# A change to a kernel

A Trainium2 kernel in Tile. Each change is traced through the code before it is run; then its result is given, and at the end why.

## The inputs

The reference program's inputs, by name, type and shape:

~~~text
L0_attn_x: float32 [4, 2048, 256]
L0_attn_w_qkv: float32 [768, 256]
L0_attn_w_out: float32 [256, 256]
L0_ffn_w_router: float32 [8, 256]
L0_ffn_w_gate: float32 [512, 256]
L0_ffn_w_down: float32 [8, 256, 512]
L0_c: float32 [4, 256]
L0_wmod: float32 [256, 1536]
~~~

## The kernel

This version passes the check below.

~~~python
import math
from contextlib import ExitStack
import concourse.bass as bass
import concourse.tile as tile
from concourse import mybir
from concourse.masks import make_identity, make_upper_triangular
from concourse._compat import with_exitstack
F32 = mybir.dt.float32
AF = mybir.ActivationFunctionType
ALU = mybir.AluOpType
AX = mybir.AxisListType
P = 128
NB, L, D = 4, 2048, 256
DH = 16
NE = 8
HID = 512
N = NB * L
CAP = math.ceil(N / NE * 1.25)
G = 512
NT = G // P
GPB = L // G
NH = D // P
HPH = P // DH
NF = HID // P
LN_EPS = 1e-5
DEN_EPS = 1e-6
GATE_EPS = 1e-6
I32 = mybir.dt.int32
SLOTS = NE * CAP
O_SMALL = D + NH * 32
O_CW, O_TOK, O_GB, W = HID, HID + NE, HID + NE + 4, HID + NE + 4 + D
FAR = 65536.0
HB = 3
TPE = CAP // P
BLOCKS = [(0, TPE % 4)] * (TPE % 4 > 0) + [(i, 4) for i in range(TPE % 4, TPE, 4)]
@with_exitstack
def adaln_block(ctx: ExitStack, tc, x, wqkvT, woutT, wrT, wgT, wdT, cT, wmod, out):
    nc = tc.nc
    PSUM = bass.MemoryType.PSUM
    const = ctx.enter_context(tc.tile_pool(name="const", bufs=1))
    ps = ctx.enter_context(tc.tile_pool(name="ps", bufs=3, space=PSUM))
    tokens = ctx.enter_context(ExitStack())
    xpool = tokens.enter_context(tc.tile_pool(name="xpool", bufs=5))
    def bank(name):
        return ps.tile([P, 512], F32, tag="bank", name=name)
    xg = x.rearrange("(g j p) d -> g p j d", p=P, j=NT)
    og = out.rearrange("(g j p) d -> g p j d", p=P, j=NT)
    xs = {}
    def load_x(g):
        xs[g] = xpool.tile([P, NT, D], F32, tag="x", name=f"x_{g}")
        nc.sync.dma_start(xs[g], xg[g])
    ident = const.tile([P, P], F32, name="ident")
    tri = const.tile([P, P], F32, name="tri")
    bd = const.tile([P, 2, DH], F32, name="bd")
    mod32 = const.tile([P, 32], F32, name="mod32")
    ones = const.tile([P, P], F32, name="ones")
    ones_g = const.tile([P, G], F32, name="ones_g")
    hsel = const.tile([P, HPH], F32, name="hsel")
    par = const.tile([P, 2], F32, name="par")
    tri8 = const.tile([P, NE, NE], F32, name="tri8")
    hpick = const.tile([P, NH, 32], F32, name="hpick")
    spread = const.tile([P, NH * HPH, DH], F32, name="spread")
    mhalf = const.tile([P, 2 * NT], F32, name="mhalf")
    vpads = [const.tile([P, NT, D // 32, 3, DH], F32, name=f"vpad{i}") for i in range(2)]
    slots = tc.dram_tile([SLOTS, W], F32, name="slots")
    mod_d = tc.dram_tile([NB, 2, D], F32, name="mod_d")
    free = const.tile([P, O_GB], F32, name="free")
    tok0 = const.tile([P, NT], F32, name="tok0")
    cnt0 = const.tile([P, NE], F32, name="cnt0")
    last_slot = const.tile([P, NE], F32, name="last_slot")
    choice = const.tile([P, 2], F32, name="choice")
    wqkv_sb = const.tile([P, NH, 3 * D], F32, name="wqkv_sb")
    wout_sb = const.tile([P, NH, D], F32, name="wout_sb")
    wr_sb = const.tile([P, NH, NE], F32, name="wr_sb")
    wg_sb = const.tile([P, NH, HID], F32, name="wg_sb")
    wr32 = const.tile([P, NH, 32], F32, name="wr32")
    modc = const.tile([P, 4, NH, NB], F32, name="modc")
    modr = const.tile([P, NB, 2, D], F32, name="modr")
    ps_sc = tokens.enter_context(tc.tile_pool(name="ps_sc", bufs=1, space=PSUM))
    ps_o = tokens.enter_context(tc.tile_pool(name="ps_o", bufs=1, space=PSUM))
    w1 = tokens.enter_context(tc.tile_pool(name="w1", bufs=1))
    w2 = tokens.enter_context(tc.tile_pool(name="w2", bufs=2))
    w4 = tokens.enter_context(tc.tile_pool(name="w4", bufs=4))
    small = tokens.enter_context(tc.tile_pool(name="small", bufs=2))
    setup = ExitStack()
    sp = setup.enter_context(tc.tile_pool(name="setup", bufs=1))
    hrows = []
    def constants_first():
        nc.gpsimd.memset(mhalf, -0.5)
        make_identity(nc, ident)
        nc.gpsimd.memset(free, 0.0)
        nc.gpsimd.memset(free[:, O_TOK : O_TOK + 1], FAR)
    def constants_heads():
        nc.gpsimd.memset(ones_g, 1.0)
        nc.gpsimd.memset(hsel, 1.0)
        nc.gpsimd.affine_select(
            out=hsel, in_=hsel, compare_op=ALU.is_ge, fill=0.0, base=0,
            pattern=[[-DH, HPH]], channel_multiplier=1,
        )
        nc.gpsimd.affine_select(
            out=hsel, in_=hsel, compare_op=ALU.is_ge, fill=0.0, base=DH - 1,
            pattern=[[DH, HPH]], channel_multiplier=-1,
        )
        for q in range(2):
            nc.vector.tensor_reduce(par[:, q : q + 1], hsel[:, q::2], AX.X, ALU.add)
        nc.gpsimd.memset(hpick, 0.0)
        for h in range(NH):
            nc.gpsimd.tensor_copy(hpick[:, h, h * HPH : (h + 1) * HPH], hsel)
    def constants_spread():
        nc.vector.tensor_reduce(mod32, ident.rearrange("p (j e) -> p e j", e=32), AX.X, ALU.add)
        nc.gpsimd.tensor_copy(spread, mod32[:, : NH * HPH].unsqueeze(2).to_broadcast([P, NH * HPH, DH]))
    def constants_last():
        make_upper_triangular(nc, tri, 1.0, diag=True)
        nc.gpsimd.tensor_copy(bd, par.unsqueeze(2).to_broadcast([P, 2, DH]))
        nc.gpsimd.memset(ones, 1.0)
        nc.gpsimd.memset(wr32, 0.0)
        nc.gpsimd.tensor_copy(wr32[:, :, :NE], wr_sb)
        nc.gpsimd.memset(tri8, 1.0)
        nc.gpsimd.affine_select(
            out=tri8, in_=tri8, compare_op=ALU.is_gt, fill=0.0, base=0,
            pattern=[[1, NE], [-1, NE]], channel_multiplier=0,
        )
        nc.gpsimd.iota(
            tok0, pattern=[[P, NT]], base=0, channel_multiplier=1, allow_small_or_imprecise_dtypes=True
        )
        nc.gpsimd.iota(
            last_slot, pattern=[[CAP, NE]], base=CAP - 1, channel_multiplier=0, allow_small_or_imprecise_dtypes=True
        )
        nc.gpsimd.iota(
            choice, pattern=[[1, 2]], base=0, channel_multiplier=0, allow_small_or_imprecise_dtypes=True
        )
        nc.gpsimd.memset(cnt0, 0.0)
        nc.gpsimd.tensor_scalar(cnt0[:1, :], last_slot[:1, :], float(-CAP), None, ALU.add)
    c_sb = sp.tile([P, NH, NB], F32, name="c_sb")
    wmod_sb = sp.tile([P, NH, 6 * D], F32, name="wmod_sb")
    sc = sp.tile([P, NH, NB], F32, name="sc")
    def load_all():
        wm = wmod.rearrange("(k p) m -> p k m", p=P)
        nc.scalar.dma_start(c_sb, cT.rearrange("(k p) b -> p k b", p=P))
        load_x(0)
        nc.scalar.dma_start(wmod_sb[:, :, : 2 * D], wm[:, :, : 2 * D])
        nc.sync.dma_start(wqkv_sb, wqkvT.rearrange("(k p) m -> p k m", p=P))
        nc.scalar.dma_start(wmod_sb[:, :, 2 * D :], wm[:, :, 2 * D :])
        load_x(1)
        nc.scalar.dma_start(wout_sb, woutT.rearrange("(k p) m -> p k m", p=P))
        nc.scalar.dma_start(wr_sb, wrT.rearrange("(k p) m -> p k m", p=P))
        nc.sync.dma_start(wg_sb, wgT.rearrange("(k p) m -> p k m", p=P))
        load_x(2)
    def silu_c():
        th = sp.tile([P, NH, NB], F32, name="th_c")
        nc.scalar.activation(th, c_sb, AF.Tanh, scale=0.5)
        nc.vector.scalar_tensor_tensor(sc, th, 1.0, c_sb, ALU.add, ALU.mult)
        nc.vector.tensor_scalar(sc, sc, 0.5, None, ALU.mult)
    def modulation_columns(which, at):
        pc = bank(f"pc_{at}")
        for i, m in enumerate(which):
            for h in range(NH):
                o = (i * NH + h) * NB
                for k in range(NH):
                    nc.tensor.matmul(
                        pc[:, o : o + NB],
                        wmod_sb[:, k, m * D + h * P : m * D + (h + 1) * P],
                        sc[:, k, :],
                        start=(k == 0),
                        stop=(k == NH - 1),
                    )
        n = NH * NB
        for i in range(2):
            nc.vector.tensor_scalar(
                modc[:, at + i].rearrange("p h b -> p (h b)"), pc[:, i * n : (i + 1) * n], float(i), None, ALU.add
            )
    mod_rows = sp.tile([NB, 2, D], F32, name="mod_rows")
    def row_products(i, pair):
        pg = bank(f"pg_{i}")
        for n, m in enumerate(pair):
            for k in range(NH):
                nc.tensor.matmul(
                    pg[:NB, n * D : (n + 1) * D], sc[:, k, :], wmod_sb[:, k, m * D : (m + 1) * D],
                    start=(k == 0), stop=(k == NH - 1),
                )
        return pg
    def gate_rows(pg):
        sgn = sp.tile([NB, 2 * D], F32, name="sgn")
        neg = sp.tile([NB, 2 * D], F32, name="neg")
        nc.vector.tensor_scalar(sgn, pg[:NB, :], 0.0, 2.0, ALU.is_ge, ALU.mult)
        nc.vector.tensor_scalar(neg, pg[:NB, :], -1.0, 0.25, ALU.mult, ALU.max)
        nc.vector.tensor_tensor(neg, neg, pg[:NB, :], ALU.max)
        nc.vector.scalar_tensor_tensor(
            mod_rows.rearrange("b a d -> b (a d)"), sgn, -1.0, neg, ALU.add, ALU.mult
        )
        nc.sync.dma_start(mod_d, mod_rows)
        for i in range(2):
            for b in range(NB):
                nc.sync.dma_start(modr[:, b, i, :], mod_d[b : b + 1, i, :].to_broadcast([P, D]))
    def token_rows():
        setup.close()
        hpool = tokens.enter_context(tc.tile_pool(name="hpool", bufs=1))
        for i in range(HB):
            hr = hpool.tile([P, NT, W], F32, name=f"hrow{i}")
            nc.gpsimd.memset(hr[:, :, O_TOK:O_GB], 0.0)
            hrows.append(hr)
    def after(later, earlier):
        for e in earlier:
            tc.add_manual_dep(
                later.ins, e.ins.name, mybir.DependencyInfo(mybir.DependencyClass.Sync, mybir.DependencyReason.DATA),
                reason="rows in DRAM",
            )
    def apart(inst, group, join=True):
        tc.declare_no_dep(inst.ins, group=group, query=mybir.DependencyQuery.ANY_SYNC, reason="different rows")
        if join:
            tc.add_to_no_dep_group(group, inst.ins)
    G_ = {}
    def sums(g):
        xn = G_["xna", g] = w1.tile([P, NT, D], F32, tag="xna", name=f"xna_{g}")
        sm = small.tile([P, NT], F32, tag="suma", name=f"suma_{g}")
        for j in range(NT):
            nc.scalar.activation(xn[:, j, :], xs[g][:, j, :], AF.Identity, accum_out=sm[:, j : j + 1])
        nm = G_["nm"] = small.tile([P, 2 * NT], F32, tag="nm", name=f"nm_{g}")
        nc.gpsimd.tensor_scalar(nm[:, NT:], sm, -1.0 / D, None, ALU.mult)
    def second_moments(g):
        nm = G_.setdefault("nm", None)
        if nm is None:
            nm = G_["nm"] = small.tile([P, 2 * NT], F32, tag="nm", name=f"nm2_{g}")
        mv = small.tile([P, NT, 2], F32, tag="mvm", name=f"mvm_{g}")
        for j in range(NT):
            nc.vector.bn_aggr(mv[:, j, :], G_["stm"][:, j, :])
        ve = G_["ve"] = small.tile([P, 2 * NT], F32, tag="ve", name=f"ve_{g}")
        nc.gpsimd.tensor_scalar(ve[:, :NT], mv[:, :, 1], LN_EPS, None, ALU.add)
        nc.gpsimd.tensor_scalar(nm[:, :NT], mv[:, :, 0], -1.0, None, ALU.mult)
    def squares(a):
        xn, nm = G_["xna", a], G_["nm"]
        sq = G_["sq", a] = small.tile([P, NT], F32, tag="sqa", name=f"sqa_{a}")
        for j in range(NT):
            nc.scalar.activation(
                xn[:, j, :], xs[a][:, j, :], AF.Square, bias=nm[:, NT + j : NT + j + 1],
                accum_out=sq[:, j : j + 1],
            )
    def deviations(m, a):
        if a is not None and ("sq", a) not in G_:
            squares(a)
        nm = G_.pop("nm")
        ve = G_.pop("ve", None)
        lo, hi = 0 if m is not None else NT, 2 * NT if a is not None else NT
        if ve is None:
            ve = small.tile([P, 2 * NT], F32, tag="ve", name=f"vea_{a}")
        if a is not None:
            nc.gpsimd.tensor_scalar(ve[:, NT:], G_.pop(("sq", a)), 1.0 / D, LN_EPS, ALU.mult, ALU.add)
        rstd = small.tile([P, 2 * NT], F32, tag="rstd", name=f"rstd_{m}_{a}")
        nc.gpsimd.tensor_tensor(rstd[:, lo:hi], ve[:, lo:hi], mhalf[:, lo:hi], ALU.pow)
        nmr = small.tile([P, 2 * NT], F32, tag="nmr", name=f"nmr_{m}_{a}")
        nc.gpsimd.tensor_tensor(nmr[:, lo:hi], nm[:, lo:hi], rstd[:, lo:hi], ALU.mult)
        G_["ns", "m"] = nmr[:, :NT], rstd[:, :NT]
        G_["ns", "a"] = nmr[:, NT:], rstd[:, NT:]
    def stats(g, j, src):
        if j == 0:
            G_["stm"] = small.tile([P, NT, 6], F32, tag="stm", name=f"stm_{g}")
        nc.vector.bn_stats(G_["stm"][:, j, :], src[:, j, :])
    def spread_of(part, which="m"):
        g, j0, n = part
        st = G_["stm"]
        mv = small.tile([P, NT, 2], F32, tag="mvm", name=f"mvm_{g}_{j0}")
        for j in range(n):
            nc.vector.bn_aggr(mv[:, j, :], st[:, j0 + j, :])
        ve = small.tile([P, NT], F32, tag="vem", name=f"vem_{g}_{j0}")
        nc.gpsimd.tensor_scalar(ve[:, :n], mv[:, :n, 1], LN_EPS, None, ALU.add)
        rstd = small.tile([P, NT], F32, tag="rstdm", name=f"rstdm_{g}_{j0}")
        nc.gpsimd.tensor_tensor(rstd[:, :n], ve[:, :n], mhalf[:, :n], ALU.pow)
        nm = small.tile([P, NT], F32, tag="nmm", name=f"nmm_{g}_{j0}")
        nc.gpsimd.tensor_scalar(nm[:, :n], mv[:, :n, 0], -1.0, None, ALU.mult)
        nmr = small.tile([P, NT], F32, tag="nmrm", name=f"nmrm_{g}_{j0}")
        nc.gpsimd.tensor_tensor(nmr[:, :n], nm[:, :n], rstd[:, :n], ALU.mult)
        G_["ns", which] = nmr, rstd
    def normalise(part, which, src, dst):
        g, j0, n = part
        nmr, rstd = G_.pop(("ns", which))
        for j in range(n):
            nc.scalar.activation(
                dst[:, j0 + j, :], src[:, j0 + j, :], AF.Identity, bias=nmr[:, j : j + 1], scale=rstd[:, j : j + 1]
            )
    def to_features(part, which, m):
        g, j0, n = part
        b = g // GPB
        xn = G_.pop(("xna", g)) if which == "a" else G_["xnm", g]
        hT = w1.tile([P, NH, G], F32, tag=f"hT{which}", name=f"hT{which}_{g}_{j0}", bufs=1 if which == "a" else 2)
        for h in range(NH):
            pt = bank(f"pt{which}_{g}_{h}_{j0}")
            for j in range(n):
                nc.tensor.transpose(pt[:, j * P : (j + 1) * P], xn[:, j0 + j, h * P : (h + 1) * P], ident)
            nc.scalar.activation(
                hT[:, h, : n * P], pt[:, : n * P], AF.Identity,
                bias=modc[:, m, h, b : b + 1], scale=modc[:, m + 1, h, b : b + 1],
            )
        G_[f"hT{which}", g if which == "a" else part] = hT
    def project(g, name, h, o, bufs, later=False):
        if h == 0:
            G_[name, g] = w2.tile([P, NH, G], F32, tag=name, name=f"{name}_{g}", bufs=bufs)
        hT, dst = G_["hTa", g], G_[name, g]
        pq = bank(f"p{name}_{g}_{h}")
        for k in range(NH):
            nc.tensor.matmul(
                pq, wqkv_sb[:, k, o + h * P : o + (h + 1) * P], hT[:, k, :], start=(k == 0), stop=(k == NH - 1)
            )
        ex = w2.tile([P, G], F32, tag="ex", name=f"ex{name}_{g}_{h}")
        nc.scalar.activation(ex, pq, AF.Exp)
        nc.scalar.activation(dst[:, h, :], pq, AF.Relu)
        if later:
            G_["ex", g, h] = ex
            return None
        return nc.vector.scalar_tensor_tensor(dst[:, h, :], ex, 1.0, dst[:, h, :], ALU.min, ALU.add)
    def finish_keys(g):
        for h in range(NH):
            kT, ex = G_["k", g], G_.pop(("ex", g, h))
            nc.vector.scalar_tensor_tensor(kT[:, h, :], ex, 1.0, kT[:, h, :], ALU.min, ALU.add)
    def values(g, j):
        hT, vp = G_["hTa", g], vpads[g % 2]
        pv = bank(f"pv_{g}_{j}")
        for i in range(2):
            for k in range(NH):
                nc.tensor.matmul(
                    pv[:, i * D : (i + 1) * D],
                    hT[:, k, (j + i) * P : (j + i + 1) * P],
                    wqkv_sb[:, k, 2 * D : 3 * D],
                    start=(k == 0),
                    stop=(k == NH - 1),
                )
        for i in range(2):
            nc.scalar.copy(
                vp[:, j + i, :, 0::2, :],
                pv[:, i * D : (i + 1) * D].rearrange("p (a q e) -> p a q e", q=2, e=DH),
            )
    def keys_by_token(g):
        kT = G_["k", g]
        kk = G_["kk", g] = w2.tile([P, NT, NH, P], F32, tag="kk", name=f"kk_{g}")
        for j in range(0, NT, 2):
            pk = bank(f"pk_{g}_{j}")
            for i in range(2):
                for h in range(NH):
                    nc.tensor.transpose(
                        pk[:, (i * NH + h) * P : (i * NH + h + 1) * P],
                        kT[:, h, (j + i) * P : (j + i + 1) * P],
                        ident,
                    )
            inst = nc.scalar.copy(kk[:, j : j + 2].rearrange("p j h s -> p (j h s)"), pk)
        return inst
    def running_keys(g, hs):
        kT = G_["k", g]
        if 0 in hs:
            G_["zc", g] = w2.tile([P, NH, G], F32, tag="zc", name=f"zc_{g}")
            G_["qs", g] = w2.tile([P, NH, G], F32, tag="qs", name=f"qs_{g}")
        zc = G_["zc", g]
        for h in hs:
            nc.vector.tensor_tensor_scan(
                zc[:, h, :], ones_g, kT[:, h, :],
                0.0 if g % GPB == 0 else G_["zc", g - 1][:, h, G - 1 : G],
                ALU.mult, ALU.add,
            )
            nc.gpsimd.tensor_tensor(G_["qs", g][:, h, :], zc[:, h, :], G_["q", g][:, h, :], ALU.mult)
    def denominators(g):
        zq = G_["qs", g]
        pd = bank(f"pd_{g}")[:, :P]
        for h in range(NH):
            for j in range(NT):
                nc.tensor.matmul(
                    pd[32 * j : 32 * j + 32, :], hpick[:, h, :], zq[:, h, j * P : (j + 1) * P],
                    start=(h == 0), stop=(h == NH - 1),
                )
        den = small.tile([P, P], F32, tag="den", name=f"den_{g}")
        nc.vector.tensor_scalar(den, pd, DEN_EPS, None, ALU.max)
        rden = small.tile([P, P], F32, tag="rden", name=f"rden_{g}")
        inst = nc.vector.reciprocal(rden, den)
        G_["rden", g] = rden
        return inst
    def scaled_q(g):
        rden, qT = G_.pop(("rden", g)), G_.pop(("q", g))
        qs = G_["qs", g]
        pr = ps_sc.tile([P, 4, NH, 2, P], F32, tag="psc", name=f"pr_{g}")
        for h in range(NH):
            for j in range(NT):
                nc.tensor.matmul(
                    pr[:, j, h, 0, :],
                    spread[32 * j : 32 * j + 32, h * HPH : (h + 1) * HPH, :].rearrange("p a e -> p (a e)"),
                    rden[32 * j : 32 * j + 32, :],
                    start=True, stop=True,
                )
        for h in range(NH):
            nc.vector.tensor_tensor(
                qs[:, h, :].rearrange("p (j t) -> p j t", t=P), qT[:, h, :].rearrange("p (j t) -> p j t", t=P),
                pr[:, :, h, 0, :], ALU.mult,
            )
    def heads_apart(g, hs=tuple(range(NH))):
        qs = G_["qs", g]
        if 0 in hs:
            G_["qeo", g] = w2.tile([P, NH, 2, G], F32, tag="qeo", name=f"qeo_{g}")
        qeo = G_["qeo", g]
        for h in hs:
            for q in range(2):
                nc.scalar.activation(qeo[:, h, q, :], qs[:, h, :], AF.Copy, scale=par[:, q : q + 1])
    def scores(g, j):
        kT, qeo = G_["k", g], G_["qeo", g]
        cols = slice(j * P, (j + 1) * P)
        psc = ps_sc.tile([P, 4, NH, 2, P], F32, tag="psc", name=f"psc_{g}_{j}")
        for h in range(NH):
            for a in range(4):
                r = 32 * a
                nc.tensor.matmul(
                    psc[:, a, h], kT[r : r + 32, h, cols], qeo[r : r + 32, h, :, cols],
                    start=True, stop=True,
                )
        for m in range(2):
            at = w4.tile([P, 2 * NH * 2, P], F32, tag="at", name=f"at_{g}_{j}_{m}")
            masked = nc.vector.tensor_tensor(
                at,
                psc[:, 2 * m : 2 * m + 2].rearrange("p i h q t -> p (i h q) t"),
                tri.unsqueeze(1).to_broadcast([P, 2 * NH * 2, P]),
                ALU.mult,
            )
            G_["at", g, j, m] = at.rearrange("p (i h q) t -> p i h q t", i=2, h=NH)
        return masked
    def keep_state(g, j):
        both, vp = G_["po"], vpads[g % 2]
        for h in range(NH):
            for a in range(4):
                nc.tensor.matmul(
                    both[32 * a : 32 * a + 32, D + 32 * h : D + 32 * h + 32],
                    G_["kk", g][:, j, h, 32 * a : 32 * a + 32], vp[:, j, h * 4 + a, 0::2, :],
                    start=True, stop=True,
                )
    def take_out(last, g, j):
        lo = 0 if last is not None else D
        hi = D + 32 * NH if g is not None else D
        both = w2.tile([P, D + 32 * NH], F32, tag="both", name=f"both_{g}_{j}")
        nc.scalar.copy(both[:, lo:hi], G_["po"][:, lo:hi])
        if last is not None:
            G_[("oT",) + last] = both[:, :D].rearrange("p (h t) -> p h t", h=NH)
        if g is None:
            return
        add = both[:, D:]
        if g % GPB == 0 and j == 0:
            G_["s_acc"] = add
        elif g % GPB == 0 and j == 1:
            s_acc = w1.tile([P, NH * 32], F32, tag="s_acc", name=f"s_acc_{g}")
            nc.gpsimd.tensor_tensor(s_acc, G_["s_acc"], add, ALU.add)
            G_["s_acc"] = s_acc
        else:
            nc.gpsimd.tensor_tensor(G_["s_acc"], G_["s_acc"], add, ALU.add)
        s_msk = w2.tile([P, NH, 2, DH], F32, tag="s_msk", name=f"s_msk_{g}_{j}")
        nc.gpsimd.tensor_tensor(
            s_msk, G_["s_acc"].rearrange("p (h q e) -> p h q e", h=NH, q=2),
            bd.unsqueeze(1).to_broadcast([P, NH, 2, DH]), ALU.mult,
        )
        G_["s_new"] = s_msk
    def out_bank(name):
        G_["po"] = ps_o.tile([P, 512], F32, tag="po", name=name)
    def from_state(g, j):
        out_bank(f"po_{g}_{j}")
        po = G_["po"]
        if g % GPB == 0 and j == 0:
            return
        for h in range(NH):
            for a in range(4):
                r = slice(32 * a, 32 * a + 32)
                nc.tensor.matmul(
                    po[r, h * P : (h + 1) * P], G_["s_old"][r, h].rearrange("p q e -> p (q e)"),
                    G_["qs", g][r, h, j * P : (j + 1) * P],
                    start=(h == 0), stop=False,
                )
    def attend(g, j):
        po, vp = G_["po"], vpads[g % 2]
        att = [G_.pop(("at", g, j, m)) for m in range(2)]
        first = g % GPB == 0 and j == 0
        for h in range(NH):
            for q in range(2):
                for a in range(4):
                    nc.tensor.matmul(
                        po[32 * a : 32 * a + 32, h * P : (h + 1) * P],
                        vp[:, j, h * 4 + a, q : q + 2, :],
                        att[a // 2][:, a % 2, h, q, :],
                        start=(first and q == 0),
                        stop=(q == 1 and (first or h == NH - 1)),
                    )
    def gated_out(b):
        wob = G_["wob", b] = w2.tile([P, NH, D], F32, tag="wob", name=f"wob_{b}")
        for h in range(NH):
            nc.gpsimd.tensor_tensor(wob[:, h, :], wout_sb[:, h, :], modr[:, b, 0, :], ALU.mult)
    def project_out(g, j):
        wob, oT, xt = G_["wob", g // GPB], G_.pop(("oT", g, j)), xs[g]
        pw = bank(f"pw_{g}_{j}")
        for h in range(NH):
            nc.tensor.matmul(pw[:, :D], oT[:, h, :], wob[:, h, :], start=(h == 0), stop=(h == NH - 1))
        nc.vector.tensor_tensor(xt[:, j, :], xt[:, j, :], pw[:, :D], ALU.add)
        stats(g, j, xt)
    to_slots, added = [], [[] for _ in range(NE + 1)]
    def second_norm(part):
        g, j0, n = part
        b, hr = g // GPB, hrows[g % HB]
        if j0 == 0:
            if g % GPB < HB:
                nc.gpsimd.tensor_copy(hr[:, :, O_GB : O_GB + D], modr[:, b, 1, :].unsqueeze(1).to_broadcast([P, NT, D]))
            nc.gpsimd.tensor_scalar(hr[:, :, O_TOK], tok0, float(g * G), None, ALU.add)
            G_["xnm", g] = w1.tile([P, NT, D], F32, tag="xnm", name=f"xnm_{g}")
        normalise(part, "m", xs[g], G_["xnm", g])
    def hidden(part, *tiles):
        g, j0, n = part
        hT, hr = G_["hTm", part], hrows[g % HB]
        for j in tiles:
            ph = bank(f"ph_{g}_{j0 + j}")
            for k in range(NH):
                nc.tensor.matmul(
                    ph, hT[:, k, j * P : (j + 1) * P], wg_sb[:, k, :], start=(k == 0), stop=(k == NH - 1)
                )
            th = w1.tile([P, HID], F32, tag="th", name=f"th_{g}_{j0 + j}")
            nc.scalar.activation(th, ph, AF.Tanh, scale=0.5)
            nc.vector.scalar_tensor_tensor(hr[:, j0 + j, :HID], th, 1.0, ph, ALU.add, ALU.mult)
    def logits(part):
        g, j0, n = part
        hT = G_["hTm", part]
        pl = bank(f"pl_{g}_{j0}")
        for k in range(NH):
            for j in range(n):
                nc.tensor.matmul(
                    pl[32 * j : 32 * j + 32, :P], wr32[:, k, :], hT[:, k, j * P : (j + 1) * P],
                    start=(k == 0), stop=(k == NH - 1),
                )
        lgT = small.tile([P, P], F32, tag="lgT", name=f"lgT_{g}_{j0}")
        nc.scalar.copy(lgT[: 32 * n, :], pl[: 32 * n, :P])
        G_["lgT", part] = lgT
    state = {}
    def logits_by_token(part, beside=False):
        g, j0, n = part
        lt = G_["po"][:, O_SMALL : O_SMALL + P] if beside else bank(f"lt_{g}_{j0}")
        G_["lt", part] = lt
        nc.tensor.transpose(lt[:, : 32 * n], G_.pop(("lgT", part))[: 32 * n, :], ident[: 32 * n, : 32 * n])
    def exponentials(part):
        g, j0, n = part
        if ("lt", part) not in G_:
            logits_by_token(part)
        lt = G_.pop(("lt", part))
        lg = lt[:, : 32 * n].rearrange("p (j e) -> p j e", j=n)[:, :, :NE]
        def tile_(name, shape, **kw):
            return small.tile([P, NT] + shape, F32, tag=name, name=f"{name}_{g}_{j0}", **kw)[:, :n]
        def wide(t):
            return t.unsqueeze(2).to_broadcast([P, n, NE])
        mx = tile_("mx", [])
        nc.vector.tensor_reduce(mx, lg, AX.X, ALU.max)
        gt_ = tile_("gates", [NE])
        nc.vector.tensor_tensor(gt_, lg, wide(mx), ALU.subtract)
        nc.scalar.activation(gt_, gt_, AF.Exp)
        G_["gates", part] = gt_
    def ranks(part, count=nc.gpsimd, meanwhile=None):
        if ("gates", part) not in G_:
            exponentials(part)
        if meanwhile is not None:
            meanwhile()
        g, j0, n = part
        gt_ = G_.pop(("gates", part))
        def tile_(name, shape, **kw):
            return small.tile([P, NT] + shape, F32, tag=name, name=f"{name}_{g}_{j0}", **kw)[:, :n]
        def wide(t):
            return t.unsqueeze(2).to_broadcast([P, n, NE])
        sm = tile_("sm", [])
        nc.vector.tensor_reduce(sm, gt_, AX.X, ALU.add)
        nc.vector.reciprocal(sm, sm)
        nc.vector.tensor_tensor(gt_, gt_, wide(sm), ALU.mult)
        shape = [P, n, NE, NE]
        other = gt_.unsqueeze(2).to_broadcast(shape)
        own = gt_.unsqueeze(3).to_broadcast(shape)
        ahead = tile_("ahead", [NE, NE], bufs=1)
        nc.vector.tensor_tensor(ahead, other, own, ALU.is_gt)
        tie = tile_("tie", [NE, NE], bufs=1)
        nc.vector.tensor_tensor(tie, other, own, ALU.is_equal)
        nc.vector.tensor_tensor(tie, tie, tri8.unsqueeze(1).to_broadcast(shape), ALU.mult)
        nc.vector.tensor_tensor(ahead, ahead, tie, ALU.add)
        mask = tile_("mask", [NE])
        rank = tile_("rank", [NE])
        nc.vector.tensor_reduce(rank, ahead, AX.X, ALU.add)
        nc.vector.tensor_scalar(mask, rank, 1.5, None, ALU.is_lt)
        cnt = small.tile([P, NT + 1, NE], F32, tag="cnt", name=f"cnt_{g}_{j0}")
        if "cnt" not in state:
            count.tensor_copy(cnt[:, 0, :], cnt0)
        else:
            count.tensor_copy(cnt[:, 0, :], state["cnt"])
        for j in range(n):
            count.tensor_tensor(cnt[:, j + 1, :], cnt[:, j, :], mask[:, j, :], ALU.add)
        state["cnt"] = cnt[:, n, :]
        G_["route", part] = gt_, mask, rank, cnt
    def positions(part):
        g, j0, n = part
        gt_, mask, rank, cnt = G_["route", part]
        pp = bank(f"pp_{g}_{j0}")
        nc.tensor.matmul(pp[:, : n * NE], tri, mask.rearrange("p j e -> p (j e)"), start=True, stop=False)
        nc.tensor.matmul(
            pp[:, : n * NE], ones, cnt[:, :n, :].rearrange("p j e -> p (j e)"), start=False, stop=True
        )
        pos = small.tile([P, NT * NE], F32, tag="pos", name=f"pos_{g}_{j0}")
        nc.scalar.copy(pos[:, : n * NE], pp[:, : n * NE])
        G_["pos", part] = pos
    def dispatch(part):
        g, j0, n = part
        gt_, mask, rank, cnt = G_.pop(("route", part))
        hr, pp = hrows[g % HB], G_.pop(("pos", part))[:, : n * NE]
        def tile_(name, shape):
            return small.tile([P, NT] + shape, F32, tag=name, name=f"{name}_{g}_{j0}")[:, :n]
        def wide(t):
            return t.unsqueeze(2).to_broadcast([P, n, NE])
        within = tile_("keep", [NE])
        pos = pp.rearrange("p (j e) -> p j e", e=NE)
        nc.vector.tensor_tensor(within, pos, last_slot.unsqueeze(1).to_broadcast([P, n, NE]), ALU.is_le)
        slot = tile_("slot", [NE])
        nc.vector.scalar_tensor_tensor(slot, within, -FAR, pos, ALU.mult, ALU.add)
        nc.vector.tensor_tensor(within, within, mask, ALU.mult)
        nc.vector.tensor_tensor(gt_, gt_, within, ALU.mult)
        s2 = tile_("s2", [])
        nc.vector.tensor_reduce(s2, gt_, AX.X, ALU.add)
        nc.vector.tensor_scalar(s2, s2, GATE_EPS, None, ALU.add)
        nc.vector.reciprocal(s2, s2)
        nc.vector.scalar_tensor_tensor(
            hr[:, j0 : j0 + n, O_CW : O_CW + NE], gt_, 0.5, wide(s2), ALU.mult, ALU.mult
        )
        idx = small.tile([P, 2, NT], I32, tag="idx", name=f"idx_{g}_{j0}")
        sel = small.tile([P, 2, NT, NE], F32, tag="sel", name=f"sel_{g}_{j0}")[:, :, :n, :]
        own_slot = small.tile([P, 2, NT], F32, tag="own_slot", name=f"own_slot_{g}_{j0}")
        both = [P, 2, n, NE]
        nc.vector.tensor_tensor(
            sel, rank.unsqueeze(1).to_broadcast(both), choice.unsqueeze(2).unsqueeze(3).to_broadcast(both),
            ALU.is_equal,
        )
        nc.vector.tensor_tensor(sel, sel, slot.unsqueeze(1).to_broadcast(both), ALU.mult)
        nc.vector.tensor_reduce(own_slot[:, :, :n], sel, AX.X, ALU.add)
        nc.vector.tensor_scalar(idx[:, :, :n], own_slot[:, :, :n], FAR, None, ALU.add)
        G_["idx", part] = idx
    def free_slots(i, then):
        for e in range(NE):
            at = e * CAP + i * P
            init = nc.sync.dma_start(slots[at : at + P, :O_GB], free)
            apart(init, "to_slots", join=False)
            after(init, [then])
    def send(part, lo, hi):
        g, j0, n = part
        idx, hr = G_["idx", part], hrows[g % HB]
        for i in range(lo, hi):
            j, c = divmod(i, 2)
            row = nc.gpsimd.indirect_dma_start(
                out=slots[:, :],
                out_offset=bass.IndirectOffsetOnAxis(ap=idx[:, c, j : j + 1], axis=0),
                in_=hr[:, j0 + j, :],
                in_offset=None,
                bounds_check=SLOTS - 1,
                oob_is_err=False,
            )
            apart(row, "to_slots")
            to_slots.append(row)
    blocks = [(e, i, n) for e in range(NE) for i, n in BLOCKS]
    rows, wds, toks, hids = {}, {}, {}, {}
    def load_weights(e):
        wds[e] = e3.tile([P, NF, D], F32, tag="wd", name=f"wd_{e}")
        nc.scalar.dma_start(wds[e], wdT[:, e * D : (e + 1) * D].rearrange("(f p) d -> p f d", p=P))
    def load_rows(b):
        e, i, n = blocks[b]
        rows[b] = e7.tile([P, 4, W], F32, tag="rows", name=f"rows_{b}")
        at = e * CAP + i * P
        src = slots[at : at + n * P, :].rearrange("(j p) w -> p j w", p=P)
        if b == 0:
            for j in range(n):
                load = (nc.scalar if j % 2 else nc.sync).dma_start(rows[b][:, j, :HID], src[:, j, :HID])
                after(load, to_slots)
            after(nc.sync.dma_start(rows[b][:, :n, HID:], src[:, :, HID:]), to_slots)
            return
        load = nc.sync.dma_start(rows[b][:, :n, :], src)
        after(load, to_slots)
    def numbers(b):
        e, i, n = blocks[b]
        toks[b] = e7.tile([P, 4], I32, tag="tok", name=f"tok_{b}")
        nc.vector.tensor_copy(toks[b][:, :n], rows[b][:, :n, O_TOK])
    def tile_features(b, j):
        if j == 0:
            hids[b] = e2.tile([P, NF, G], F32, tag="hid", name=f"hid_{b}")
        pt = bank(f"pte_{b}_{j}")
        for f in range(NF):
            nc.tensor.transpose(pt[:, f * P : (f + 1) * P], rows[b][:, j, f * P : (f + 1) * P], ident)
        nc.scalar.copy(hids[b][:, :, j * P : (j + 1) * P], pt.rearrange("p (f t) -> p f t", t=P))
    def down(b, j):
        e, i, n = blocks[b]
        pe = ps_e.tile([P, 512], F32, tag="pe", name=f"pe_{b}_{j}")
        for f in range(NF):
            nc.tensor.matmul(
                pe[:, :D], hids[b][:, f, j * P : (j + 1) * P], wds[e][:, f, :],
                start=(f == 0), stop=(f == NF - 1),
            )
        y = e7.tile([P, D], F32, tag="y", name=f"y_{b}_{j}")
        nc.vector.scalar_tensor_tensor(
            y, pe[:, :D], rows[b][:, j, O_CW + e : O_CW + e + 1], rows[b][:, j, O_GB : O_GB + D],
            ALU.mult, ALU.mult,
        )
        put = nc.gpsimd.indirect_dma_start(
            out=out[:, :],
            out_offset=bass.IndirectOffsetOnAxis(ap=toks[b][:, j : j + 1], axis=0),
            in_=y,
            in_offset=None,
            bounds_check=N - 1,
            oob_is_err=False,
            compute_op=ALU.add,
        )
        after(put, added[e])
        apart(put, f"expert_{e}")
        added[e + 1].append(put)
    NG = N // G
    ET = mybir.EngineType
    with tc.manual_schedule(engines={ET.PE, ET.Activation, ET.DVE, ET.Pool}):
        def first_norm(g):
            G_["xna", g] = w1.tile([P, NT, D], F32, tag="xna", name=f"xna_{g}")
            for j in range(NT):
                stats(g, j, xs[g])
            spread_of((g, 0, NT), "a")
        load_all()
        constants_first()
        silu_c()
        first_norm(0)
        modulation_columns((0, 1), 0)
        normalise((0, 0, NT), "a", xs[0], G_["xna", 0])
        constants_heads()
        for vp in vpads:
            nc.vector.memset(vp, 0.0)
        to_features((0, 0, NT), "a", 0)
        constants_spread()
        free_slots(0, project(0, "k", 0, D, 2))
        project(0, "k", 1, D, 2)
        project(0, "q", 0, 0, 1)
        running_keys(0, (0,))
        project(0, "q", 1, 0, 1)
        running_keys(0, (1,))
        first_norm(1)
        values(0, 0)
        gates = row_products(0, (2, 5))
        constants_last()
        normalise((1, 0, NT), "a", xs[1], G_["xna", 1])
        denominators(0)
        values(0, 2)
        scaled_q(0)
        heads_apart(0)
        gate_rows(gates)
        to_features((1, 0, NT), "a", 0)
        free_slots(1, keys_by_token(0))
        out_bank("po_first")
        last = None
        for s in range(NG * NT + 1):
            g, j = divmod(s, NT)
            tail = s >= (NG - 1) * NT
            nxt = g + 1 if g + 1 < NG else None
            nrm = g + 2 if g + 2 < NG else None
            far = g + 3 if g + 3 < NG else None
            prv = (g - 1, 0, NT) if g >= 1 and not tail else None
            old = (g - 2, 0, NT) if g >= 2 and not tail else None
            early = g == NG - 2
            def done(last=last):
                if last is not None:
                    project_out(*last)
                    if last[1] == NT - 1:
                        added[0].append(nc.sync.dma_start(og[last[0]], xs[last[0]]))
            if g < NG:
                masked = scores(g, j)
                if 4 + s < TPE:
                    free_slots(4 + s, masked)
            if prv is not None and j == (2 if early else 3):
                logits(prv)
            if prv is not None and j == 2 and not early:
                second_norm(prv)
            if not tail and j == 0 and s > 0 and nrm is not None:
                squares(nrm)
            if not tail and j == 3 and far is not None:
                sums(far)
            if last is not None:
                attend(*last)
            grow = g < NG and not (g % GPB == GPB - 1 and j == NT - 1)
            if grow:
                keep_state(g, j)
            if last is not None or grow:
                take_out(last, g if grow else None, j)
            if tail:
                p13, p14 = (NG - 3, 0, NT), (NG - 2, 0, NT)
                p15a, p15b = (NG - 1, 0, 2), (NG - 1, 2, 2)
                t = s - (NG - 1) * NT
                if t == 0:
                    done()
                    spread_of(p14)
                    positions(p13)
                    dispatch(p13)
                    hidden(p13, 2, 3)
                elif t == 1:
                    second_norm(p14)
                    done()
                    send(p13, 0, 4)
                elif t == 2:
                    to_features(p14, "m", 2)
                    done()
                    logits(p14)
                    send(p13, 4, 6)
                    spread_of(p15a)
                    send(p13, 6, 8)
                    hidden(p14, 0)
                    exponentials(p14)
                    second_norm(p15a)
                elif t == 3:
                    done()
                    hidden(p14, 1)
                    ranks(p14)
                    to_features(p15a, "m", 2)
                else:
                    done()
                    spread_of(p15b)
                    positions(p14)
                    logits(p15a)
                    logits_by_token(p15a)
                    dispatch(p14)
                    send(p14, 0, 4)
                    hidden(p14, 2, 3)
                    second_norm(p15b)
                    to_features(p15b, "m", 2)
                    ranks(p15a, nc.vector)
                    logits(p15b)
                    logits_by_token(p15b)
                    hidden(p15a, 0, 1)
                    positions(p15a)
                    exponentials(p15b)
                    hidden(p15b, 0, 1)
                    dispatch(p15a)
                    send(p14, 4, 8)
                    send(p15a, 0, 4)
                    ranks(p15b, nc.vector)
                    positions(p15b)
                    dispatch(p15b)
                    send(p15b, 0, 4)
            if old is not None and j == 3 and not early:
                send(old, 0, 3)
            if s == 0:
                free_slots(2, project(1, "k", 0, D, 2))
                free_slots(3, project(1, "k", 1, D, 2))
                gated_out(0)
                sums(2)
                load_x(3)
            elif s == 2:
                modulation_columns((3, 4), 2)
                token_rows()
            if tail:
                pass
            elif j == 0:
                if g >= 3:
                    send((g - 3, 0, NT), 3, 6)
                if nxt is not None:
                    project(nxt, "q", 0, 0, 1)
                done()
                if prv is not None:
                    second_moments(prv[0])
                if nxt is not None:
                    project(nxt, "q", 1, 0, 1)
                if nrm is not None or prv is not None:
                    deviations(g - 1 if prv is not None else None, nrm)
                if nxt is not None:
                    running_keys(nxt, (0,))
                if old is not None:
                    hidden(old, 0)
            elif j == 1:
                if nxt is not None:
                    keys_by_token(nxt)
                if early:
                    second_norm(prv)
                done()
                if old is not None:
                    positions(old)
                if nxt is not None:
                    running_keys(nxt, (1,))
                if nrm is not None:
                    normalise((nrm, 0, NT), "a", xs[nrm], G_["xna", nrm])
                if nxt is not None:
                    values(nxt, 0)
                    values(nxt, 2)
                if old is not None:
                    hidden(old, 1)
                if early:
                    hidden(old, 2, 3)
                    to_features(prv, "m", 2)
                    dispatch(old)
                if g + 4 < NG:
                    load_x(g + 4)
            elif j == 2:
                if g >= 3:
                    send((g - 3, 0, NT), 6, 8)
                if nxt is not None:
                    denominators(nxt)
                if early:
                    logits_by_token(prv)
                    send(old, 0, 4)
                if nrm is not None:
                    to_features((nrm, 0, NT), "a", 0)
                done()
                if old is not None and not early:
                    hidden(old, 2)
                if nxt is not None:
                    scaled_q(nxt)
                if early:
                    ranks(prv)
                elif old is not None:
                    dispatch(old)
                if prv is not None and not early:
                    to_features(prv, "m", 2)
            else:
                if nxt is not None:
                    heads_apart(nxt, (0,))
                if nrm is not None:
                    project(nrm, "k", 0, D, 2, later=True)
                if nxt is not None:
                    heads_apart(nxt, (1,))
                if old is not None and not early:
                    hidden(old, 3)
                if prv is not None and not early:
                    logits_by_token(prv, beside=True)
                    ranks(prv, meanwhile=done)
                else:
                    done()
                if early:
                    send(old, 4, 8)
                    hidden(prv, 0, 1)
                if nrm is not None:
                    project(nrm, "k", 1, D, 2, later=True)
                if nrm is not None:
                    finish_keys(nrm)
                if g % GPB == GPB - 1 and g + 1 < NG:
                    gated_out(g // GPB + 1)
            last = None
            if g < NG:
                from_state(g, j)
                G_["s_old"] = G_.get("s_new")
                last = (g, j)
    tokens.close()
    ps_e = ctx.enter_context(tc.tile_pool(name="ps_e", bufs=5, space=PSUM))
    e2 = ctx.enter_context(tc.tile_pool(name="e2", bufs=2))
    e3 = ctx.enter_context(tc.tile_pool(name="e3", bufs=3))
    e7 = ctx.enter_context(tc.tile_pool(name="e7", bufs=7))
    nb, per = len(blocks), len(BLOCKS)
    with tc.manual_schedule(engines={ET.PE, ET.Activation, ET.DVE, ET.Pool}):
        for e in range(2):
            load_weights(e)
        for b in range(2 * per):
            load_rows(b)
        for b in range(2):
            numbers(b)
        tiles = [(b, j) for b in range(nb) for j in range(blocks[b][2])]
        for t in tiles[:2]:
            tile_features(*t)
        for i, (b, j) in enumerate(tiles):
            if j == 0 and b >= per and b % per == 0 and b + per < nb:
                load_weights(blocks[b + per][0])
                for k in range(per):
                    load_rows(b + per + k)
            down(b, j)
            if i + 2 < len(tiles):
                tile_features(*tiles[i + 2])
            if j == 0 and b + 2 < nb:
                numbers(b + 2)
def kernel(L0_attn_x, L0_attn_w_qkv, L0_attn_w_out, L0_ffn_w_router, L0_ffn_w_gate, L0_ffn_w_down, L0_c, L0_wmod):
    import numpy as np
    import concourse.bacc as bacc
    from concourse.bass_utils import run_bass_kernel_spmd
    def arr(a):
        return np.ascontiguousarray(np.asarray(a))
    ins = {
        "x": arr(L0_attn_x).reshape(N, D),
        "wqkvT": arr(np.asarray(L0_attn_w_qkv).T),
        "woutT": arr(np.asarray(L0_attn_w_out).T),
        "wrT": arr(np.asarray(L0_ffn_w_router).T),
        "wgT": arr(np.asarray(L0_ffn_w_gate).T),
        "wdT": arr(np.asarray(L0_ffn_w_down).transpose(2, 0, 1)).reshape(HID, NE * D),
        "cT": arr(np.asarray(L0_c).T),
        "wmod": arr(L0_wmod),
    }
    nc = bacc.Bacc("TRN2", target_bir_lowering=False, num_devices=1)
    aps = [
        nc.dram_tensor(f"in_{name}_dram", a.shape, mybir.dt.from_np(a.dtype), kind="ExternalInput").ap()
        for name, a in ins.items()
    ]
    o = nc.dram_tensor("out_0_dram", (N, D), F32, kind="ExternalOutput").ap()
    with tile.TileContext(nc) as tc:
        adaln_block(tc, *aps, o)
    r = run_bass_kernel_spmd(nc, [{f"in_{n}_dram": a for n, a in ins.items()}], core_ids=[0])
    return r.results[0]["out_0_dram"].reshape(NB, L, D)
~~~

## The check

Each version is built for the chip and then run in the instruction-level simulator with its race detector on. The run must end, and the outputs must be finite and agree with the reference within bounds. A version can fail by a data race, a semaphore race, a deadlock, NaN or inf, wrong values, a read of memory that it has not written, or a refusal by the build. The simulator fills memory that was never written with NaN and refuses most reads of bytes that still belong to an earlier tile. Tile gives a tile its slot at its first write; tiles of one tag take their slots in the order in which the code first writes them, while other ready work may be reordered; a deadlock over slots is found when the kernel is built. The race detector takes semaphore waits and drains, with what follows from them, as order. Queue order serves between TensorE's matmuls and transposes, except in the row-tile case below; on another engine it does not order a compute instruction's write after an earlier compute instruction's read, whatever the distance. It also counts as data races, when nothing orders them, two engines on one PSUM bank and 32-partition quadrant, reads included; two matmuls from different row tiles of one tiling mode into one bank and quadrant; and two Pool instructions in which different Q7 cores both read or both write the same 16 partitions, the cores being counted from each operand's start partition. A wait on an engine's compute instruction covers its earlier compute instructions. Most reads of SBUF or PSUM bytes last written under another tensor's name are refused, padding included.

## Change 1, to the kernel above

~~~diff
--- before.py
+++ after.py
@@ -499,11 +499,11 @@
             nc.gpsimd.tensor_scalar(hr[:, :, O_TOK], tok0, float(g * G), None, ALU.add)
             G_["xnm", g] = w1.tile([P, NT, D], F32, tag="xnm", name=f"xnm_{g}")
         normalise(part, "m", xs[g], G_["xnm", g])
-    def hidden(part, *tiles):
+    def hidden(part, *tiles, banks=None):
         g, j0, n = part
         hT, hr = G_["hTm", part], hrows[g % HB]
         for j in tiles:
-            ph = bank(f"ph_{g}_{j0 + j}")
+            ph = bank(f"ph_{g}_{j0 + j}") if banks is None else banks.pop(0)
             for k in range(NH):
                 nc.tensor.matmul(
                     ph, hT[:, k, j * P : (j + 1) * P], wg_sb[:, k, :], start=(k == 0), stop=(k == NH - 1)
@@ -796,36 +796,40 @@
                     send(p13, 4, 6)
                     spread_of(p15a)
                     send(p13, 6, 8)
-                    hidden(p14, 0)
                     exponentials(p14)
                     second_norm(p15a)
+                    hidden(p14, 0)
                 elif t == 3:
                     done()
-                    hidden(p14, 1)
+                    to_features(p15a, "m", 2)
                     ranks(p14)
-                    to_features(p15a, "m", 2)
                 else:
                     done()
                     spread_of(p15b)
+                    free_banks = ps_sc.tile([P, 4, HID], F32, tag="psc", name="ph_last")
+                    banks = [free_banks[:, i % 4, :] for i in range(7)]
                     positions(p14)
                     logits(p15a)
                     logits_by_token(p15a)
                     dispatch(p14)
+                    second_norm(p15b)
+                    hidden(p14, 1, banks=banks)
                     send(p14, 0, 4)
-                    hidden(p14, 2, 3)
-                    second_norm(p15b)
+                    exponentials(p15a)
                     to_features(p15b, "m", 2)
+                    hidden(p14, 2, banks=banks)
                     ranks(p15a, nc.vector)
                     logits(p15b)
                     logits_by_token(p15b)
-                    hidden(p15a, 0, 1)
+                    hidden(p14, 3, banks=banks)
+                    send(p14, 4, 8)
                     positions(p15a)
                     exponentials(p15b)
-                    hidden(p15b, 0, 1)
+                    hidden(p15a, 0, 1, banks=banks)
                     dispatch(p15a)
-                    send(p14, 4, 8)
                     send(p15a, 0, 4)
                     ranks(p15b, nc.vector)
+                    hidden(p15b, 0, 1, banks=banks)
                     positions(p15b)
                     dispatch(p15b)
                     send(p15b, 0, 4)
@@ -876,7 +880,6 @@
                 if old is not None:
                     hidden(old, 1)
                 if early:
-                    hidden(old, 2, 3)
                     to_features(prv, "m", 2)
                     dispatch(old)
                 if g + 4 < NG:
@@ -892,10 +895,12 @@
                 if nrm is not None:
                     to_features((nrm, 0, NT), "a", 0)
                 done()
-                if old is not None and not early:
+                if old is not None:
                     hidden(old, 2)
                 if nxt is not None:
                     scaled_q(nxt)
+                if early:
+                    hidden(old, 3)
                 if early:
                     ranks(prv)
                 elif old is not None:
~~~

### Trace

1. The hunks, in order:
   - `hidden` gains `banks=None`; its `ph` comes either from the three-buffer tag `bank` or from a list.
   - Tail t==2: `hidden(p14, 0)` moves behind `exponentials(p14)` and `second_norm(p15a)`.
   - Tail t==3: `hidden(p14, 1)` leaves; `to_features(p15a, ...)` moves ahead of `ranks(p14)`.
   - Tail t==4: a new `psc` tile `ph_last` gives seven list entries. `second_norm(p15b)`, `exponentials(p15a)` and the `hidden` calls are re-placed. `send(p14, 4, 8)` moves earlier.
   - Early j==1 (g = 14): `hidden(old, 2, 3)` goes.
   - Early j==2: `hidden(old, 2)` and `hidden(old, 3)` arrive. Tags touched include `bank`, `psc`, `hTm` and `th`.

2. List length and shapes. The calls take 1 + 1 + 1 + 2 + 2 = 7 entries, and `range(7)` supplies 7. `ph_last` is [128, 4, 512] fp32, 8192 bytes per partition, or four banks. The old `psc` tile is 4·2·2·128·4 = 8192 bytes, so the slot does not grow. Each slice is 2048 bytes, one whole bank, and legal as a matmul target. The Trainium skill's PSUM page limits one matmul output to one bank, and that holds.

3. Is the `psc` slot free? Its last owner is `psc_15_3`, written at s = 63 and read by the two DVE `tensor_tensor` instructions of `scores`. At s = 64 `g < NG` is false, so no new `scores` follows. Those reads come before any t==4 code, so the slot is released. Entries 4 to 6 reuse slices 0 to 2 of one tile. The second writer there must follow the Tanh and `scalar_tensor_tensor` reads of the first, a dependency Tile tracks; both are already behind it in code order.

4. Early sends. For g = 14, `old` = (12, 0, 4). `send(old, 0, 4)` covers i = 0..3, hence tiles 0 and 1, written by `hidden(old, 0)` at j==0 and `hidden(old, 1)` at j==1. Tiles 2 and 3 leave with `send(old, 4, 8)` at j==3, after both new calls at j==2. `dispatch(old)` writes other columns of `hr`. No row leaves early.

5. Early banks at j==2. `logits_by_token(prv)` opens `lt_13`, read only in `ranks(prv)`. Between them come `pw`, `ph_12_2` and `ph_12_3`, against `bufs=3`. Would `ph_12_3` need the slot of `lt_13`? Under strict rotation, yes: its matmul would wait for a DVE read standing behind its own DVE consumer. But slots come from a free pool. The passing version also holds `lt_15_0` over two `ph` and two `pt` banks before `ranks(p15a)`. So the slot of `pw` can serve once DVE has read it, and this place closes.

6. Early `hTm`. `to_features(prv)` at j==1 writes `hTm_13` while `hTm_12` is still to be read by `hidden(old, 2)` and `hidden(old, 3)`. Two tiles are live, and the tag has `bufs=1 if which == "a" else 2`, so both fit. `hTm_14` is first written at t==2, after all of those reads.

7. Tail `hTm`, in first-write order:
   - `hTm_14_0` at t==2 takes the slot that `hTm_12` left.
   - `hTm_15_0` at t==3 takes the slot of `hTm_13`, whose last readers are `hidden(p13, 2, 3)` at t==0.
   - `hTm_15_2` at t==4, from `to_features(p15b, "m", 2)`, needs a third place.

   Which tile has been released by then? `hTm_15_0` is still to be read by `hidden(p15a, 0, 1, banks=banks)`. `hTm_14_0` is still to be read by `hidden(p14, 2, banks=banks)` and `hidden(p14, 3, banks=banks)`, both below `to_features(p15b, ...)`. The old code finished `hidden(p14, 2, 3)` above that line, so only one slot was held there.

8. Can the engines run past the missing slot? The block is under `tc.manual_schedule(engines={ET.PE, ET.Activation, ET.DVE, ET.Pool})`, so each compute engine keeps the code's order. From `to_features(p15b)` on, PE has:
   - transposes for h = 0 and 1 into two `bank` tiles, which do not need `hTm_15_2`;
   - the matmuls of `hidden(p14, 2)`, which read `hTm_14_0` and write the slice `banks.pop(0)`;
   - `logits(p15b)`, whose `rhs` is `hT[:, k, j * P : (j + 1) * P]` of `hTm_15_2`;
   - `logits_by_token(p15b)`;
   - the matmuls of `hidden(p14, 3)`, the last readers of `hTm_14_0`.

   The ACT instruction `nc.scalar.activation(hT[:, h, : n * P], ...)` is the first write of `hTm_15_2`. It waits until `hTm_14_0` or `hTm_15_0` is released. The release of `hTm_14_0` waits for `hidden(p14, 3)` on PE. That stands behind `logits(p15b)`, which waits for the ACT write. This is a cycle.

9. Does releasing `hTm_15_0` break it? Its last readers, `hidden(p15a, 0, 1)`, stand later on PE than `logits(p15b)`. That path is blocked at the same point. The shorter p15 parts do not help either: the tile is allocated as [P, NH, G] whatever `n` is.

10. A second effect of the stuck ACT write: the Tanh of `hidden(p14, 2)` also stands behind it, as does its DVE consumer. These only lengthen the blockage.

11. The remaining places, briefly:
    - `second_norm(p15b)` writes `xnm_15` tiles 2 and 3; `to_features(p15a)` reads tiles 0 and 1 of the same tile. `spread_of(p15b)` sets `G_["ns", "m"]` before it is popped.
    - `exponentials(p15a)` comes after `dispatch(p14)`. The `gates` tag has two buffers, and the tile of p14 is finished when p15b asks.
    - `send(p14, 0, 4)` follows `hidden(p14, 1)` and `send(p14, 4, 8)` follows `hidden(p14, 3)`.
    - In t==3, `ranks(p14)` finds `gates` from `exponentials(p14)` of t==2.

12. Weighing. The new bank list, the moved sends and the early part close. The `hTm` tag does not: three tiles are live on two slots at `to_features(p15b)`, and the read that would free one is ordered on PE behind a consumer of the third. Nothing here depends on timing, and a slot deadlock is found when the kernel is built, before any simulated value or race. The forecast is a deadlock over the `hTm` slots.

Verdict before the run: it deadlocks (chance of passing: 4 in 100).

### Result

The version deadlocked.

~~~text
DeadlockException: Deadlock detected!
Tile hTm_15_2_7997 (needed by I-8001, InstActivation from kernel.py::289) is waiting for a slot of tag 'hTm' of pool 'w1' (bufs=2); all of that tag's slots are held by hTm_14_0_7753, hTm_15_0_7867.
If the tiles on a line above must be live at the same time, raise bufs= for their tag or give some of them another tag.
  line 986, in kernel: with tile.TileContext(nc) as tc:
~~~

## Trying a fix

Steps 7 to 9 found this: `hTm_15_2` waits at I-8001, the activation at line 289, with both of `bufs=2` slots held by `hTm_14_0` and `hTm_15_0`. A repair must put p14's last reads before `to_features(p15b, "m", 2)`; reordering takes no extra SBUF.

~~~diff
--- before.py
+++ after.py
@@ -817,10 +817,9 @@
                     send(p14, 0, 4)
                     exponentials(p15a)
+                    hidden(p14, 2, 3, banks=banks)
                     to_features(p15b, "m", 2)
-                    hidden(p14, 2, banks=banks)
                     ranks(p15a, nc.vector)
                     logits(p15b)
                     logits_by_token(p15b)
-                    hidden(p14, 3, banks=banks)
                     send(p14, 4, 8)
                     positions(p15a)
~~~

All reads of `hTm_14_0` now precede the first write of `hTm_15_2`, so two slots suffice. The seven list entries keep their order, and both `th` consumers depend only on earlier work. `lt_15_0` is already read by `exponentials(p15a)`, leaving `bank` slots for the two `pt` tiles. `send(p14, 4, 8)` still follows its rows. The remaining risk is a race or another slot fault that the failed build hid, which looks small. Chance of passing: 88 in 100.

The patched version passed the check.

The pass confirms that the ordering fits two `hTm` slots; the patched version was not run on a chip. It cures the fault and gives up only the placement of p14's tiles 2 and 3 behind later p15 work. The cause's "A repair must put p14's last reads before" is too strong: the message also offers more `bufs` or another tag. Placing both tiles just ahead of `logits(p15b)` is another candidate, untested.

## Why change 1 failed

A tile takes its slot at its first write, and where all slots of the tag are held, that write waits until an earlier tile has been released. The check states the first half. That a tile stays held until its last access is not stated there, but fits the message and the pass. `manual_schedule` keeps PE in code order, so the releasing read in `hidden(p14, 3, banks=banks)` stood behind `logits(p15b)`, which reads the tile not yet written. The kernel before the change had `hidden(p14, 2, 3)` ahead of `to_features(p15b, "m", 2)`, which left a slot free.

On a chip. The build stops while the instructions are being ordered, so no program exists and nothing reaches a chip.

The trace in hindsight. The forecast was right. Step 7 decided it with its count of live tiles, and step 8 closed the cycle through PE order. The patched version keeps the early reordering, the `ph_last` banks and the earlier `send(p14, 4, 8)`, and passes, so these parts stand in the build and in the simulator. Step 5 leaned partly on the passing kernel holding `lt_15_0` over two `ph` and two `pt` banks; the pass settles that doubt for the build. No step rested on left-out lines.

To carry over. When a change moves the last reader of a rotating tile below the first write of a later tile of that tag, count the live tiles against `bufs` at that write. Then check whether the releasing reader waits, directly or through the kept order of the engines, for that first write, as it does when it stands on its engine behind a consumer of the new tile.
